# A change to a kernel

A Trainium2 kernel in raw Bass. Each change is traced through the code before it is run; then its result is given, and at the end why.

## The kernel

This version passes the check below. Parts that the changes do not touch are left out, as marked.

~~~python
from contextlib import ExitStack
import numpy as np
import concourse.bass as bass
from concourse import mybir
F32 = mybir.dt.float32
F32R = mybir.dt.float32r
I32 = mybir.dt.int32
ALU = mybir.AluOpType
ACT = mybir.ActivationFunctionType
AX = mybir.AxisListType
P = 128
B, S, D = 8, 512, 256
T = B * S
TILES = T // P
DC = D // P
BANK = 512
LAYERS, TAPS = 3, 4
# ... lines 18 to 23 left out
class Stage:
    def __init__(self, nc, ctx, tag):
        self.nc, self.ctx, self.tag, self.sems = nc, ctx, tag, []
        ctx.callback(self.close)
    def close(self):
        with self.nc.Block() as block:
            @block.gpsimd
            def _(pool):
                for sem in self.sems:
                    pool.sem_clear(sem)
    def sb(self, name, shape, dt=F32):
        return self.ctx.enter_context(self.nc.sbuf_tensor(f"{self.tag}_{name}", shape, dt))
    def ps(self, name, shape=(P, BANK), dt=F32):
# ... lines 37 to 51 left out
GB = B // PAIRS
UNITS = LAYERS * PAIRS
PAD = 4
def recurrent_layers(nc, xT, gate_w, cols, h_out):
    with ExitStack() as ctx:
        st = Stage(nc, ctx, "rec")
        H = st.sb("H", [P, DC, B, PAD + S])
        W = st.sb("W", [P, LAYERS, 3, DC, D])
        CV = st.sb("CV", [P, LAYERS, DC, COLS])
        LNA = st.sb("LNA", [P, LAYERS, DC, 4])
        floor = st.sb("floor", [P, S])
        mean_w = st.sb("mean_w", [P, P])
        eps = st.sb("eps", [P, 1])
        shape = [P, DC, GB, S]
        XC = [st.sb(f"XC{k}", shape) for k in range(2)]
        R = st.sb("R", shape)
        I = st.sb("I", shape)
# ... lines 69 to 71 left out
        M = st.sb("M", [P, DC, GB, S + 1])
        RT = [st.sb(f"RT{k}", shape) for k in range(2)]
        HS = [st.sb(f"HS{k}", shape) for k in range(2)]
        SQ = [st.sb(f"SQ{k}", [P, DC, S]) for k in range(2)]
        RS = [st.sb(f"RS{k}", [P, S]) for k in range(2)]
# ... lines 77 to 104 left out
        xv = xT.rearrange("(c p) (b s) -> p c b s", p=P, s=S)
        def where(u):
            return u // PAIRS, u % PAIRS
        @block.sync
        def _(sp):
            for g in range(PAIRS):
                for c in range(DC):
                    sp.dma_start(H[:, c, GB * g:GB * (g + 1), PAD:], xv[:, c, GB * g:GB * (g + 1)]).then_inc(s_x[g], 16)
# ... lines 113 to 117 left out
            hv = h_out.rearrange("(c p) (b s) -> p c b s", p=P, s=S)
            for g in range(PAIRS):
                sp.wait_ge(s_norm, DC * GB * ((LAYERS - 1) * PAIRS + g + 1))
                for c in range(DC):
                    sp.dma_start(hv[:, c, GB * g:GB * (g + 1)], H[:, c, GB * g:GB * (g + 1), PAD:]).then_inc(s_out, 16)
            sp.wait_ge(s_out, 16 * DC * PAIRS)
        @block.gpsimd
        def _(pool):
            nc.gpsimd.memset(H[:, :, :, 0:PAD], 0.0).then_inc(s_const, 1)
# ... lines 127 to 130 left out
            for u in range(UNITS):
# ... lines 132 to 134 left out
                nc.gpsimd.tensor_tensor(RT[u % 2][:], M[:, :, :, 1:], M[:, :, :, 0:S], ALU.subtract).then_inc(s_d, 1)
# ... lines 136 to 138 left out
        def _(act):
            own = Chain(act, s_act)
            def conv_start(u):
                l, g = where(u)
# ... lines 143 to 149 left out
                for c in range(DC):
                    nc.scalar.activation(XC[u % 2][:, c], H[:, c, GB * g:GB * (g + 1), PAD:], ACT.Identity,
                                         bias=CV[:, l, c, COL_CONV_B:COL_CONV_B + 1],
                                         scale=CV[:, l, c, TAPS - 1:TAPS]).then_inc(s_conv0, 1)
            def gates(u):
                l, g = where(u)
# ... lines 156 to 167 left out
            def squares_of_decay(u):
                l, g = where(u)
# ... lines 170 to 172 left out
                for c in range(DC):
                    nc.scalar.activation(A2[u % 2][:, c], R[:, c], ACT.Exp,
                                         scale=LNA[:, l, c, 2:3]).then_inc(s_a2, 1)
            def ratio_and_root(u):
                act.wait_ge(s_d, u + 1)
                nc.scalar.activation(RT[u % 2][:], RT[u % 2][:], ACT.Exp).then_inc(s_ratio, 1)
                act.wait_ge(s_v, u + 1)
                own.after(nc.scalar.activation(A2[u % 2][:], A2[u % 2][:], ACT.Ln, scale=-1.0))
                nc.scalar.activation(A2[u % 2][:], A2[u % 2][:], ACT.Exp, scale=0.5).then_inc(s_root, 1)
# ... lines 182 to 189 left out
            def rms(u):
                for b in range(GB):
# ... lines 192 to 196 left out
                    nc.scalar.activation(RS[n % 2][:], RS[n % 2][:], ACT.Exp, scale=-0.5).then_inc(s_rs, 1)
# ... lines 198 to 222 left out
        def _(pe):
            pe.wait_ge(s_w, 16 * 10)
            pe.wait_ge(s_const, 5)
            def gate_products(u):
                l, g = where(u)
                n = 2 * DC * GB * u
                for m in range(2):
                    for o in range(DC):
                        for b in range(GB):
# ... lines 232 to 236 left out
                            for k in range(DC):
                                mm = nc.tensor.matmul(gate_ps[(n - 1) % 2][:], W[:, l, m, k, o * P:(o + 1) * P],
                                                      XC[u % 2][:, k, b], start=(k == 0), stop=(k == DC - 1))
                            mm.then_inc(s_gate_mm, 1)
            def out_products(u):
                l, g = where(u)
# ... lines 243 to 245 left out
                for b in range(GB):
                    for o in range(DC):
                        for k in range(DC):
                            mm = nc.tensor.matmul(y_ps[b][o][:], W[:, l, 2, k, o * P:(o + 1) * P],
                                                  HS[u % 2][:, k, b], start=(k == 0), stop=(k == DC - 1))
                    mm.then_inc(s_out_mm, 1)
            def mean_squares(u):
                for b in range(GB):
# ... lines 254 to 256 left out
                    for k in range(DC):
                        mm = nc.tensor.matmul(ms_ps[b][:], mean_w[:], SQ[(GB * u + b) % 2][:, k],
                                              start=(k == 0), stop=(k == DC - 1))
                    mm.then_inc(s_ms, 1)
# ... lines 261 to 268 left out
        def _(dve):
            own = Chain(dve, s_dve)
            def conv(u):
                l, g = where(u)
                dve.wait_ge(s_conv0, DC * (u + 1))
                for tap in range(TAPS - 1):
                    if tap:
                        dve.wait_ge(s_dve, own.n)
                    for c in range(DC):
                        ins = nc.vector.scalar_tensor_tensor(
                            out=XC[u % 2][:, c], in0=H[:, c, GB * g:GB * (g + 1), PAD - 3 + tap:PAD - 3 + tap + S],
# ... lines 280 to 285 left out
            def decay(u):
                l, g = where(u)
# ... lines 288 to 313 left out
            def normalise(u):
                l, g = where(u)
                for b in range(GB):
                    n = GB * u + b
                    dve.wait_ge(s_rs, n + 1)
                    for o in range(DC):
                        nc.vector.scalar_tensor_tensor(out=H[:, o, GB * g + b, PAD:], in0=y_ps[b][o][:],
# ... lines 321 to 335 left out
QT = 4
# ... lines 337 to 339 left out
def join(nc, tag, x, ys, out, ident, *, yT=None, rms_w=None, affine=None, outT=None, router=None, logits=None):
    N = JOIN_BUFS
    with ExitStack() as ctx:
        st = Stage(nc, ctx, tag)
        X = [st.sb(f"X{k}", [P, QT, D]) for k in range(N)]
        Y = [st.sb(f"Y{k}", [P, QT, D]) for k in range(N)]
# ... lines 346 to 354 left out
        if rms_w is not None:
            YT = [st.sb(f"YT{k}", [P, DC, QT * P]) for k in range(2)]
# ... lines 357 to 361 left out
        if transposed:
            ZT = [st.sb(f"ZT{k}", [P, DC, QT * P]) for k in range(2)]
            z_ps = [st.ps(f"z{k}") for k in range(DC)]
        if router is not None:
            E = router.shape[1]
            WG = st.sb("WG", [P, DC, E])
# ... lines 368 to 396 left out
        def _(sp):
            def load(q):
# ... lines 399 to 406 left out
                sp.dma_start(X[q % N][:], tokens(x, q)).then_inc(s_x[q % N], 16)
# ... lines 408 to 446 left out
        def _(pe):
            def y_transposes(q):
                pe.wait_ge(s_yt_in[q % 2], 16 * (q // 2 + 1))
                for pair in range(QT // 2):
                    n = QT // 2 * q + pair
                    if n >= QT:
                        pe.wait_ge(s_y, 2 * (n - QT + 1))
                    for t in range(2):
                        j = 2 * pair + t
                        for c in range(DC):
                            at = t * D + c * P
                            mm = nc.tensor.transpose(y_ps[n % QT][:, at:at + P], YT[q % 2][:, c, j * P:(j + 1) * P], ident[:])
                    mm.then_inc(s_yt, 1)
            def z_transposes(q):
                pe.wait_ge(s_z, QT * (q + 1))
                for c in range(DC):
                    if q >= 1:
                        pe.wait_ge(s_zc, DC * (q - 1) + c + 1)
                    for j in range(QT):
                        mm = nc.tensor.transpose(z_ps[c][:, j * P:(j + 1) * P], Y[q % N][:, j, c * P:(c + 1) * P], ident[:])
                    mm.then_inc(s_zt, 1)
            def logit_products(q):
                pe.wait_ge(s_zc, DC * (q + 1))
                for j in range(QT):
                    for c in range(DC):
                        at = (QT * q + j) * E
                        mm = nc.tensor.matmul(L_ps[:, at:at + E], ZT[q % 2][:, c, j * P:(j + 1) * P], WG[:, c],
                                              start=(c == 0), stop=(c == DC - 1))
                mm.then_inc(s_lg, 1)
# ... lines 476 to 485 left out
        def _(act):
# ... lines 487 to 489 left out
            def inverse_root(dst, src, bias, scale, done):
                own.after(nc.scalar.activation(dst, src, ACT.Ln, bias=bias, scale=scale))
                nc.scalar.activation(dst, dst, ACT.Exp, scale=-0.5).then_inc(done, 1)
# ... lines 493 to 511 left out
            def copies(q):
# ... lines 513 to 516 left out
                for c in range(DC):
                    act.wait_ge(s_zt, DC * q + c + 1)
                    nc.scalar.copy(ZT[q % 2][:, c], z_ps[c][:]).then_inc(s_zc, 1)
# ... lines 520 to 527 left out
        def _(dve):
# ... lines 529 to 547 left out
            def add(q):
# ... lines 549 to 575 left out
                nc.vector.tensor_tensor(Y[k][:], X[k][:], Y[k][:], ALU.add).then_inc(s_sum, 1)
# ... lines 577 to 622 left out
def route(nc, tag, E, K, C, logits, bias, comb_out, TOK, TE, background=()):
    NT = slot_tiles(E, K)
    CAP = T // E
    with ExitStack() as ctx:
        st = Stage(nc, ctx, tag)
        big = [P, E, TILES]
        PR = st.sb("PR", big)
        V = st.sb("V", big)
        SEL = st.sb("SEL", big)
        OH = [st.sb(f"OH{k}", big) for k in range(K)]
# ... lines 633 to 652 left out
        SI = st.sb("SI", [P, K, TILES], I32)
        LO_I = st.sb("LO_I", [P, K, TILES], I32)
        HI_I = st.sb("HI_I", [P, K, TILES], I32)
        LO = st.sb("LO", [P, K, TILES])
        HI = st.sb("HI", [P, K, TILES])
        SF = st.sb("SF", [P, K, TILES])
# ... lines 659 to 681 left out
        TURNS = TILES * K // SLOTS_AT_ONCE
# ... lines 683 to 702 left out
        def _(act):
            act.wait_ge(s_sub, 1)
            nc.scalar.activation(LB[:], LB[:], ACT.Exp).then_inc(s_exp, 1)
        @block.tensor
        def _(pe):
# ... lines 708 to 717 left out
            if K == 1:
# ... lines 719 to 725 left out
            def fill(g, half, first=False, last=False):
                pe.wait_ge(s_oh, g + 1)
                for r in range(SLOTS_AT_ONCE):
                    pe.wait_ge(s_loh, g * SLOTS_AT_ONCE + (r + 1))
                    nc.tensor.matmul(tok_ps[:, 0:NT], LOH[half][:, r], HOH[half][:, r],
# ... lines 731 to 733 left out
            with pe.Fori(1, TURNS // 2 - 1) as h:
                for half in range(2):
                    fill(h * 2 + half, half)
# ... lines 737 to 739 left out
        def _(dve):
# ... lines 741 to 753 left out
            def best(values, out):
                after(v.tensor_reduce(m1[:], values[:].rearrange("p e j -> p j e"), AX.X, ALU.max))
                after(v.tensor_tensor(A[:], values[:], over_e(m1[:]), ALU.is_equal))
                after(v.tensor_tensor(A[:], A[:], WE[:].to_broadcast(big), ALU.mult))
                after(v.tensor_reduce(m2[:], A[:].rearrange("p e j -> p j e"), AX.X, ALU.max))
# ... lines 759 to 766 left out
            after(v.tensor_reduce(m1[:], src[:], AX.X, ALU.max))
            v.tensor_tensor(LB[:], src[:], m1[:].unsqueeze(2).to_broadcast([P, TILES, E]), ALU.subtract).then_inc(s_sub, 1)
            dve.wait_ge(s_exp, 1)
            after(v.tensor_reduce(m1[:], LB[:], AX.X, ALU.add))
            after(v.reciprocal(m2[:], m1[:]))
            after(v.tensor_tensor(PR[:], LB[:].rearrange("p j e -> p e j"), over_e(m2[:]), ALU.mult))
            if K == 1:
                after(v.memset(thr[:], 0))
                after(v.memset(bit[:], 1 << 29))
                with dve.Fori(0, 30) as i:
# ... lines 777 to 781 left out
                    v.tensor_reduce(cnt[:], A[:], AX.X, ALU.add).then_inc(s_mask, 1)
# ... lines 783 to 793 left out
                counted(v.tensor_reduce(cnt[:], SEL[:], AX.X, ALU.add))
# ... lines 795 to 800 left out
                after(v.tensor_reduce(m1[:], SEL[:].rearrange("p e j -> p j e"), AX.X, ALU.max))
                after(v.tensor_scalar(m2[:], m1[:], -1.0, 1.0, ALU.mult, ALU.add))
                after(v.tensor_tensor(SEL[:], SEL[:], over_e(m2[:]), ALU.max))
                after(v.tensor_tensor(V[:], PR[:], SEL[:], ALU.mult))
                after(v.scalar_tensor_tensor(out=flat(V), in0=flat(SEL), scalar=-1.0, in1=flat(V), op0=ALU.add, op1=ALU.add))
                best(V, OH[0])
                counted(v.tensor_copy(SEL[:], OH[0][:]))
                v.tensor_tensor(CB[:].rearrange("p j e -> p e j"), OH[0][:], PR[:], ALU.mult).then_inc(s_comb, 1)
            else:
                after(v.tensor_copy(V[:], PR[:]))
                for k in range(K):
                    best(V, OH[k])
                    after(v.scalar_tensor_tensor(out=flat(V), in0=flat(OH[k]), scalar=-2.0, in1=flat(V), op0=ALU.mult, op1=ALU.add))
                after(v.tensor_tensor(A[:], OH[0][:], OH[1][:], ALU.add))
                for k in range(2, K - 1):
                    after(v.tensor_tensor(A[:], A[:], OH[k][:], ALU.add))
                counted(v.tensor_tensor(SEL[:], A[:], OH[K - 1][:], ALU.add))
                after(v.tensor_tensor(CB[:].rearrange("p j e -> p e j"), SEL[:], PR[:], ALU.mult))
                after(v.tensor_reduce(m1[:], CB[:], AX.X, ALU.add))
# ... lines 820 to 829 left out
            for k in range(K):
                after(v.tensor_tensor(A[:], RANK[:], OH[k][:], ALU.mult))
                after(v.tensor_reduce(SF[:, k], A[:].rearrange("p e j -> p j e"), AX.X, ALU.add))
# ... lines 833 to 839 left out
            after(v.tensor_reduce(TES[:], TEF[:], AX.X, ALU.add))
            after(v.tensor_scalar(TE[:], TES[:], float(E - 1), None, ALU.min))
            def one_hots(g, half):
                if not isinstance(g, int) or g >= 2:
                    dve.wait_ge(s_free, SLOTS_AT_ONCE * (g - 1))
                hi = HI[:, 0, bass.ds(g * SLOTS_AT_ONCE, SLOTS_AT_ONCE)].unsqueeze(2) if K == 1 else HI[:, :, bass.ds(g, 1)]
                wide = [P, SLOTS_AT_ONCE, NT]
                v.tensor_tensor(HOH[half][:], C["iota"][:, 0:NT].unsqueeze(1).to_broadcast(wide), hi.to_broadcast(wide),
                                ALU.is_equal).then_inc(s_oh, 1)
                for r in range(SLOTS_AT_ONCE):
                    k, j = (0, bass.ds(g * SLOTS_AT_ONCE + r, 1)) if K == 1 else (r, bass.ds(g, 1))
                    v.tensor_scalar(LOH[half][:, r], C["iota"][:, 0:P], LO[:, k, j], C["token"][:, j],
# ... lines 852 to 854 left out
            with dve.Fori(1, TURNS // 2) as h:
                for half in range(2):
                    one_hots(h * 2 + half, half)
# ... lines 858 to 860 left out
F = 512
FC = F // P
W_EXPERT = DC * F
# ... lines 864 to 866 left out
def experts(nc, tag, E, K, xe, TOK, TE, W1, W2, w_loaded, ident, outs, biases=None):
    NT = slot_tiles(E, K)
    R = SLOTS_AT_ONCE
    with ExitStack() as ctx:
        st = Stage(nc, ctx, tag)
        IDG = [st.sb(f"IDG{r}", [P, 1], I32) for r in range(R)]
        IDS = [st.sb(f"IDS{r}", [P, 1], I32) for r in range(R)]
        XG = [st.sb(f"XG{r}", [P, D + E]) for r in range(R)]
        XT = [st.sb(f"XT{r}", [P, DC, P]) for r in range(2)]
        HB = [st.sb(f"HB{r}", [P, F]) for r in range(2)]
        HT = [st.sb(f"HT{r}", [P, FC, P]) for r in range(2)]
        Y = [st.sb(f"Y{r}", [P, D]) for r in range(R)]
# ... lines 879 to 907 left out
        def _(sp):
# ... lines 909 to 911 left out
            if K > 1:
# ... lines 913 to 917 left out
        def _(pool):
# ... lines 919 to 929 left out
            def scatter(n, r, g):
                if K > 1:
# ... lines 932 to 936 left out
                nc.gpsimd.indirect_dma_start(out=outs[r % len(outs)], out_offset=bass.IndirectOffsetOnAxis(ap=IDS[r][:], axis=0),
                                             in_=Y[r][:], in_offset=None, bounds_check=last_token, oob_is_err=False,
                                             compute_op=ALU.add if K > 1 else ALU.bypass).then_inc(s_sc[r % 2], 16)
# ... lines 940 to 945 left out
            if K > 1:
# ... lines 947 to 959 left out
        def _(pe):
            def x_transposes(n, r, lap):
                pe.wait_ge(s_xg[r], (lap + 1) * 16)
                wait(pe, s_xt, n - 1)
                for c in range(DC):
                    mm = nc.tensor.transpose(xt_ps[r % 2][:, c * P:(c + 1) * P], XG[r][:, c * P:(c + 1) * P], ident[:])
                mm.then_inc(s_xt_mm, 1)
            def hidden(n, r):
# ... lines 968 to 970 left out
                for c in range(DC):
                    mm = nc.tensor.matmul(h_ps[r % 2][:], XT[r % 2][:, c], W1[:, bass.ds(e * W_EXPERT + c * F, F)],
                                          start=(c == 0), stop=(c == DC - 1))
                mm.then_inc(s_h_mm, 1)
            def hidden_transposes(n, r):
                pe.wait_ge(s_h, n + 1)
                wait(pe, s_ht, n - 1)
                for f in range(FC):
                    mm = nc.tensor.transpose(ht_ps[r % 2][:, f * P:(f + 1) * P], HB[r % 2][:, f * P:(f + 1) * P], ident[:])
                mm.then_inc(s_ht_mm, 1)
            def rows(n, r):
# ... lines 982 to 984 left out
                for f in range(FC):
                    mm = nc.tensor.matmul(y_ps[r % 2][:], HT[r % 2][:, f], W2[:, bass.ds(e * W_EXPERT + f * D, D)],
                                          start=(f == 0), stop=(f == FC - 1))
                mm.then_inc(s_y_mm, 1)
# ... lines 989 to 1007 left out
        def _(act):
            act.preload_act_table_set("gelu_and_others")
            def x_copy(n, r):
                act.wait_ge(s_xt_mm, n + 1)
                wait(act, s_h_mm, n - 1)
                nc.scalar.copy(XT[r % 2][:].rearrange("p c t -> p (c t)"), xt_ps[r % 2][:]).then_inc(s_xt, 1)
# ... lines 1014 to 1021 left out
            def gate(n, r, g):
# ... lines 1023 to 1030 left out
                nc.scalar.activation(Y[r][:], src[:], ACT.Copy, scale=XG[r][:, bass.ds(e + D, 1)]).then_inc(s_y, 1)
# ... lines 1032 to 1080 left out
H = 16
DH = D // H
KC = S // P
SCALE = float(D) ** -0.5
HG = 4
NGROUPS = B * H // HG
VW = DH + 1
REL_A, REL_B = S // H + 8 * (KC - 1), 2 * H - 1
def projections(nc, xT, wq, wk, wv, qk, V):
    with ExitStack() as ctx:
        st = Stage(nc, ctx, "prj")
        W = st.sb("W", [P, 3, DC, D])
        X = [st.sb(f"X{k}", [P, DC, S]) for k in range(2)]
        HI = [st.sb(f"HI{k}", [P, 2, DC, S], F32R) for k in range(2)]
        LO = [st.sb(f"LO{k}", [P, 2, DC, S], F32R) for k in range(2)]
# ... lines 1096 to 1108 left out
        def _(sp):
            for m, w in enumerate((wq, wk, wv)):
                sp.dma_start(W[:, m], w.rearrange("(c p) o -> p c o", p=P)).then_inc(s_w, 16)
            def store(b):
                for part, (tile, ready) in enumerate(((HI, s_hi), (LO, s_lo))):
                    sp.wait_ge(ready, NP * (b + 1))
                    for m in range(2):
                        dst = qk[m, part].rearrange("(c p) t -> p c t", p=P)[:, :, b * S:(b + 1) * S]
                        sp.dma_start(dst, tile[b % 2][:, m].bitcast(F32)).then_inc(s_st[b % 2], 16)
            for b in range(B):
# ... lines 1119 to 1121 left out
                sp.dma_start(X[b % 2][:], xT.rearrange("(c p) t -> p c t", p=P)[:, :, b * S:(b + 1) * S]).then_inc(s_x[b % 2], 16)
                if b >= 1:
                    store(b - 1)
            store(B - 1)
            for k in range(2):
                sp.wait_ge(s_st[k], 64 * B // 2)
        @block.gpsimd
        def _(pool):
            nc.gpsimd.memset(V[:, :, :, DH:VW], 1.0)
        @block.tensor
        def _(pe):
            pe.wait_ge(s_w, 48)
            for b in range(B):
                pe.wait_ge(s_x[b % 2], 16 * (b // 2 + 1))
                for m in range(2):
                    for o in range(DC):
# ... lines 1138 to 1141 left out
                        for c in range(DC):
                            mm = nc.tensor.matmul(qk_ps[n][:], W[:, m, c, o * P:(o + 1) * P], X[b % 2][:, c],
                                                  start=(c == 0), stop=(c == DC - 1))
                        mm.then_inc(s_qk, 1)
                for half in range(2):
                    if b >= 1:
                        pe.wait_ge(s_v, 2 * (b - 1) + half + 1)
                    for j in range(2):
                        at = (2 * half + j) * P
                        for c in range(DC):
                            mm = nc.tensor.matmul(v_ps[half][:, j * D:(j + 1) * D], X[b % 2][:, c, at:at + P], W[:, 2, c],
                                                  start=(c == 0), stop=(c == DC - 1))
                    mm.then_inc(s_vmm, 1)
        @block.scalar
        def _(act):
            for b in range(B):
                if b >= 2:
                    act.wait_ge(s_st[b % 2], 64 * (b // 2))
                for n in range(NP):
                    act.wait_ge(s_qk, NP * b + n + 1)
                    nc.scalar.copy(HI[b % 2][:, n // DC, n % DC], qk_ps[n][:]).then_inc(s_hi, 1)
                for half in range(2):
                    act.wait_ge(s_vmm, 2 * b + half + 1)
                    tile = b * KC + 2 * half
                    nc.scalar.copy(V[:, tile:tile + 2, :, 0:DH],
                                   v_ps[half][:].rearrange("p (j h d) -> p j h d", j=2, h=H)).then_inc(s_v, 1)
        @block.vector
        def _(dve):
            for b in range(B):
                if b >= 2:
                    dve.wait_ge(s_st[b % 2], 64 * (b // 2))
                for n in range(NP):
                    dve.wait_ge(s_hi, NP * b + n + 1)
                    nc.vector.tensor_tensor(LO[b % 2][:, n // DC, n % DC], qk_ps[n][:],
                                            HI[b % 2][:, n // DC, n % DC].bitcast(F32), ALU.subtract).then_inc(s_lo, 1)
def relative_part(nc, rel, V, ident, out, background=()):
    with ExitStack() as ctx:
        st = Stage(nc, ctx, "rel")
        G = st.sb("G", [P, REL_A, REL_B])
        VB = st.sb("VB", [P, KC, H, B, DH])
        O = [st.sb(f"O{k}", [P, S]) for k in range(2)]
        OUT = st.sb("OUT", [P, TILES, D])
        o_ps = [st.ps(f"o_ps{k}") for k in range(2)]
        t_ps = [st.ps(f"t_ps{k}") for k in range(2)]
        s_g = st.sem("table_loaded")
        s_vb = st.sem("values_ready")
        s_mm = st.sem("product")
        s_o = st.sem("product_copied")
        s_t = st.sem("transposed")
        s_c = st.sem("tokens_ready")
        s_st = st.sem("stored")
        block = ctx.enter_context(nc.Block())
        @block.sync
        def _(sp):
            sp.dma_start(G[:], rel).then_inc(s_g, 16)
            sp.wait_ge(s_c, H)
            sp.dma_start(out.rearrange("(j p) d -> p j d", p=P), OUT[:]).then_inc(s_st, 16)
            sp.wait_ge(s_st, 16)
        @block.gpsimd
        def _(pool):
            for dst, src, loaded in background:
                pool.dma_start(dst, src).then_inc(loaded, 16)
            v = V[:].rearrange("p (b k) h w -> p k h b w", k=KC)
            for kc in range(KC):
                nc.gpsimd.tensor_copy(VB[:, kc], v[:, kc, :, :, 0:DH]).then_inc(s_vb, 1)
        @block.tensor
        def _(pe):
            pe.wait_ge(s_g, 16)
            for h in range(H + 1):
                if h < H:
                    if h >= 2:
                        pe.wait_ge(s_o, h - 1)
                    for kc in range(KC):
                        a0, b0 = 8 * (KC - 1 - kc), H - 1 - h
                        if h == 0:
                            pe.wait_ge(s_vb, kc + 1)
                        mm = nc.tensor.matmul(o_ps[h % 2][:], VB[:, kc, h].rearrange("p b d -> p (b d)"),
                                              G[:, a0:a0 + S // H, b0:b0 + H], start=(kc == 0), stop=(kc == KC - 1))
                    mm.then_inc(s_mm, 1)
                if h >= 1:
                    g = h - 1
                    pe.wait_ge(s_o, g + 1)
                    if g >= 2:
                        pe.wait_ge(s_c, g - 1)
                    for qc in range(KC):
                        mm = nc.tensor.transpose(t_ps[g % 2][:, qc * P:(qc + 1) * P], O[g % 2][:, qc * P:(qc + 1) * P], ident[:])
                    mm.then_inc(s_t, 1)
        @block.scalar
        def _(act):
            for h in range(H):
                act.wait_ge(s_mm, h + 1)
                if h >= 2:
                    act.wait_ge(s_t, h - 1)
                nc.scalar.copy(O[h % 2][:], o_ps[h % 2][:]).then_inc(s_o, 1)
        @block.vector
        def _(dve):
            for h in range(H):
                dve.wait_ge(s_t, h + 1)
# ... lines 1240 to 1245 stand in the diff
        st = Stage(nc, ctx, "att")
        Q = [st.sb(f"Q{k}", [P, HG, S], F32R) for k in range(STACKS)]
        K = [st.sb(f"K{k}", [P, HG, S], F32R) for k in range(STACKS)]
# ... lines 1249 to 1255 stand in the diff
        OUT = [st.sb(f"OUT{k}", [P, KC, D]) for k in range(2)]
        s_ps = [st.ps(f"s_ps{k}") for k in range(2)]
        st_ps = [st.ps(f"st_ps{k}", (P, 2 * BANK)) for k in range(2)]
        o_ps = st.ps("o_ps")
        x_ps = st.ps("x_ps")
        s_zero = st.sem("stacks_zeroed")
        s_set = st.sem("stacks_set")
        s_ld = [st.sem(f"stack_loaded{k}") for k in range(STACKS)]
        s_rel = [st.sem(f"rel_loaded{k}") for k in range(2)]
        s_smm = st.sem("scores")
        s_mx = st.sem("maximum_ready")
        s_mt = st.sem("maxima_transposed")
        s_mh = st.sem("maxima_high")
        s_ml = st.sem("maxima_low")
        s_mr = [st.dge_sem(f"maxima_stacked{k}") for k in range(STACKS)]
        s_stm = st.sem("scores_T")
        s_p = st.sem("weights_ready")
        s_pv = st.sem("head_summed")
        s_ot = st.sem("sums_copied")
        s_otr = st.sem("sums_transposed")
        s_o = st.sem("group_out")
        s_dve = st.sem("dve_chain")
        s_st = [st.dge_sem(f"stored{k}") for k in range(2)]
        block = ctx.enter_context(nc.Block())
        LOADS = 7 * 16
        def where(n):
            return n // (H // HG), n % (H // HG)
        def load(eng, n):
            b, g = where(n)
            k = n % STACKS
            if n >= STACKS:
                eng.wait_ge(s_stm, 2 * HG * (n - STACKS + 1))
            def rows(m, part):
                return qk[m, part, g * HG * DH:(g + 1) * HG * DH, b * S:(b + 1) * S].rearrange("(h d) s -> d h s", d=DH)
            for i, (pq, pk) in enumerate(((0, 0), (1, 0), (0, 1))):
                eng.dma_start(Q[k][i * DH:(i + 1) * DH].bitcast(F32), rows(0, pq)).then_inc(s_ld[k], 16)
                eng.dma_start(K[k][i * DH:(i + 1) * DH].bitcast(F32), rows(1, pk)).then_inc(s_ld[k], 16)
            eng.dma_start(Q[k][ROW_M:ROW_M + 2].bitcast(F32), Q[k][ROW_M + 2:ROW_M + 4].bitcast(F32)).then_inc(s_ld[k], 16)
        def tokens(a, b):
            return a.rearrange("(j p) d -> p j d", p=P)[:, KC * b:KC * (b + 1), :]
        @block.sync
        def _(sp):
            sp.wait_ge(s_set, 2 * STACKS + 2)
            for n in range(NGROUPS + 1):
                if n < NGROUPS:
                    load(sp, n)
                    b, g = where(n)
                    if g == 0:
                        if b >= 2:
                            sp.wait_ge(s_st[b % 2], 16 * (b // 2))
                        sp.dma_start(OUT[b % 2][:], tokens(rel_out, b)).then_inc(s_rel[b % 2], 16)
        @block.gpsimd
        def _(pool):
            for k in range(STACKS):
                nc.gpsimd.memset(Q[k][:].bitcast(F32), 0.0).then_inc(s_set, 1)
                nc.gpsimd.memset(K[k][:].bitcast(F32), 0.0).then_inc(s_zero, 1)
            pool.wait_ge(s_zero, STACKS)
            for k in range(STACKS):
                nc.gpsimd.memset(K[k][32:64].bitcast(F32), -1.0).then_inc(s_set, 1)
            def store(b):
                pool.wait_ge(s_o, H // HG * (b + 1))
                pool.dma_start(tokens(out, b), OUT[b % 2][:]).then_inc(s_st[b % 2], 16)
            for n in range(NGROUPS):
                k = n % STACKS
                for row, (tile, ready) in enumerate(((MH, s_mh), (ML, s_ml))):
                    pool.wait_ge(ready, n + 1)
                    pool.dma_start(Q[k][ROW_M + row:ROW_M + row + 1].bitcast(F32), tile[n % 2][:].bitcast(F32)).then_inc(s_mr[k], 16)
                b, g = where(n)
                if b >= 1 and g == H // HG - 1:
                    store(b - 1)
            store(B - 1)
            for k in range(2):
# ... lines 1328 to 1343 stand in the diff
                    pe.wait_ge(s_o, n - 2)
# ... lines 1345 to 1402 stand in the diff
            def high(n):
                act.wait_ge(s_mt, n + 1)
# ... lines 1405 to 1443 stand in the diff
                x = x_ps[:].rearrange("p (k h w) -> p k h w", k=KC, h=HG)
                own.after(nc.vector.reciprocal(RC[n % 2][:], x[:, :, :, DH:VW]))
                ins = nc.vector.tensor_tensor(TMP[n % 2][:], x[:, :, :, 0:DH], RC[n % 2][:].to_broadcast([P, KC, HG, DH]), ALU.mult)
                own.after(ins)
                dve.wait_ge(s_rel[b % 2], 16 * (b // 2 + 1))
                o = OUT[b % 2][:, :, g * HG * DH:(g + 1) * HG * DH]
                nc.vector.tensor_tensor(o, o, TMP[n % 2][:].rearrange("p k h d -> p k (h d)"), ALU.add).then_inc(s_o, 1)
# ... lines 1451 to 1471 stand in the diff
    for e in range(E):
        if W1 is not None:
            loads.append((W1[:, e * W_EXPERT:(e + 1) * W_EXPERT].rearrange("p (c f) -> p c f", c=DC),
                          w1[e].rearrange("(c p) f -> p c f", p=P), loaded))
        if W2 is not None:
            loads.append((W2[:, e * W_EXPERT:(e + 1) * W_EXPERT].rearrange("p (c f) -> p c f", c=FC),
                          w2[e].rearrange("(c p) f -> p c f", p=P), loaded))
    return loads
def two_layers(nc, xT, x, gate_w, cols, norm_out_w, wg0, w1_0, w2_0, wq, wk, wv, rel, gamma, beta,
               router_w, router_b, w1_1, b1, w2_1, b2, out):
    E0, E1, K1 = w1_0.shape[0], w1_1.shape[0], 4
    def dram(name, shape):
        return nc.dram_tensor(name, shape, F32).ap()
    hT = dram("recurrent_T", (D, T))
    x1 = dram("x1", (T, D + E0))
    moe0 = dram("moe0", (T, D))
    x2 = dram("x2", (T, D))
    x2T = dram("x2_T", (D, T))
    qk = dram("qk_pairs", (2, 2, D, T))
    att_rel = dram("attention_bias_part", (T, D))
    att = dram("attention", (T, D))
    x3 = dram("x3", (T, D + E1))
    moe1 = [dram(f"moe1_{k}", (T, D)) for k in range(2)]
    whole = ExitStack()
    s_ident, s_patterns, s_w0, s_w1 = (whole.enter_context(nc.semaphore(name)) for name in (
        "ident_zeroed", "patterns_set", "experts0_loaded", "experts1_loaded"))
    with ExitStack() as ctx:
        def sb(c, name, shape, dt=F32):
            return c.enter_context(nc.sbuf_tensor(name, shape, dt))
        NT0, NT1 = slot_tiles(E0, 1), slot_tiles(E1, K1)
        ident = sb(ctx, "ident", [P, P])
        C = {"iota": sb(ctx, "iota", [P, max(NT0, NT1)]), "token": sb(ctx, "token", [P, TILES]),
             "ones": sb(ctx, "ones", [P, P]), "below": sb(ctx, "below", [P, P])}
        TOK = sb(ctx, "TOK", [P, NT1], I32)
        TE = sb(ctx, "TE", [1, NT1], I32)
        identity(nc, ident, s_ident)
        constants(nc, C, s_patterns)
        recurrent_layers(nc, xT, gate_w, cols, hT)
        with ExitStack() as layer:
            W1, W2 = (sb(layer, f"W{k}_0", [P, E0 * W_EXPERT]) for k in (1, 2))
            logits = sb(layer, "logits0", [P, TILES, E0])
            join(nc, "n0", x, None, x1[:, 0:D], ident, yT=hT, rms_w=norm_out_w, router=wg0, logits=logits)
            route(nc, "r0", E0, 1, C, logits, None, x1[:, D:], TOK[:, 0:NT0], TE[:, 0:NT0],
                  expert_loads(W1, W2, w1_0, w2_0, E0, s_w0))
            experts(nc, "f0", E0, 1, x1, TOK, TE, W1, W2, [(s_w0, 32 * E0)], ident, [moe0])
        W1 = sb(ctx, "W1_1", [P, E1 * W_EXPERT])
        join(nc, "n1", x1[:, 0:D], [moe0], x2, ident, outT=x2T)
        with ExitStack() as layer:
            V = sb(layer, "V", [P, TILES, H, VW])
            projections(nc, x2T, wq, wk, wv, qk, V)
            relative_part(nc, rel, V, ident, att_rel, expert_loads(W1, None, w1_1, w2_1, E1, s_w1))
            attention(nc, qk, V, ident, att_rel, att)
        W2 = sb(ctx, "W2_1", [P, E1 * W_EXPERT])
        with ExitStack() as layer:
            logits = sb(layer, "logits1", [P, TILES, E1])
            join(nc, "n2", x2, [att], x3[:, 0:D], ident, affine=(1e-3, gamma, beta), router=router_w, logits=logits)
            route(nc, "r1", E1, K1, C, logits, router_b, x3[:, D:], TOK, TE, expert_loads(None, W2, w1_1, w2_1, E1, s_w1))
        experts(nc, "f1", E1, K1, x3, TOK, TE, W1, W2, [(s_w1, 32 * E1)], ident, moe1, (b1, b2))
    join(nc, "n3", x3[:, 0:D], moe1, out, None)
    whole.close()
def kernel(**inputs):
    import numpy as _np
    import concourse.bacc as _bacc
    from concourse import mybir as _mybir
    from concourse.bass_utils import run_bass_kernel_spmd as _run
    a = {k: _np.asarray(v) for k, v in inputs.items()}
    def channels(name):
        return a[name].reshape(LAYERS, DC, P, -1).transpose(2, 0, 1, 3)
    x = a["L0_attn_x"].reshape(T, D)
    gate_w = _np.stack([a["L0_attn_wr_w"], a["L0_attn_wi_w"], a["L0_attn_wo_w"]], 1).transpose(0, 1, 3, 2)
    cols = _np.concatenate([channels("L0_attn_" + n) for n in ("conv_w", "conv_b", "wr_b", "wi_b", "log_a", "norm_w")], -1)
    table = a["L1_attn_rel_table"]
    cc = _np.arange(P // H)[:, None, None]
    ra = _np.arange(REL_A)[None, :, None] - 8 * (KC - 1)
    rb = _np.arange(REL_B)[None, None, :] - (H - 1)
    position = _np.clip(S // H * rb + cc - ra + S - 1, 0, table.shape[0] - 1)
    rel = table[position].transpose(0, 3, 1, 2).reshape(P, REL_A, REL_B)
    arrays = {
        "xT": x.T, "x": x, "gate_w": gate_w, "cols": cols.reshape(P, -1), "norm_out_w": a["L0_attn_norm_out_w"],
        "wg0": a["L0_ffn_Wg"], "w1_0": a["L0_ffn_W1"], "w2_0": a["L0_ffn_W2"],
# ... lines 1552 to 1565 left out
    return r.results[0]["out"].reshape(B, S, D)
~~~

## The check

Each version is built for the chip and then run in the instruction-level simulator with its race detector on. The run must end, and the outputs must be finite and agree with the reference within bounds. A version can fail by a data race, a semaphore race, a deadlock, NaN or inf, wrong values, a read of memory that it has not written, or a refusal by the build. The simulator fills memory that was never written with NaN and refuses most reads of bytes that still belong to an earlier tile.

## Change 1, to the kernel above

~~~diff
--- before.py
+++ after.py
@@ -1240,6 +1240,8 @@
                 nc.vector.tensor_copy(OUT[:, :, h * DH:(h + 1) * DH].rearrange("p (b k) d -> p k b d", k=KC),
                                       t_ps[h % 2][:].rearrange("p (k b d) -> p k b d", k=KC, b=B)).then_inc(s_c, 1)
 STACKS = 3
+HEADS = B * H
+LEAD = HG + 2
 ROW_M = 3 * DH
 def attention(nc, qk, V, ident, rel_out, out):
     with ExitStack() as ctx:
@@ -1249,7 +1251,7 @@
         MX = [st.sb(f"MX{k}", [P, KC, HG]) for k in range(2)]
         MH = [st.sb(f"MH{k}", [HG, S], F32R) for k in range(2)]
         ML = [st.sb(f"ML{k}", [HG, S], F32R) for k in range(2)]
-        PT = [st.sb(f"PT{k}", [P, KC, S]) for k in range(3)]
+        PT = [st.sb(f"PT{k}", [P, KC, S]) for k in range(4)]
         OT = [st.sb(f"OT{k}", [P, S]) for k in range(2)]
         RC = [st.sb(f"RC{k}", [P, KC, HG, 1]) for k in range(2)]
         TMP = [st.sb(f"TMP{k}", [P, KC, HG, DH]) for k in range(2)]
@@ -1328,16 +1330,16 @@
                 pool.wait_ge(s_st[k], 16 * B // 2)
         @block.tensor
         def _(pe):
-            def scores(n, h):
+            def scores(i, qc):
+                n, h = i // HG, i % HG
                 k = n % STACKS
-                if h == 0:
+                if h == 0 and qc == 0:
                     pe.wait_ge(s_ld[k], LOADS * (n // STACKS + 1))
-                for qc in range(KC):
-                    i = (n * HG + h) * KC + qc
-                    if i >= 2:
-                        pe.wait_ge(s_mx, i - 1)
-                    nc.tensor.matmul(s_ps[i % 2][:], Q[k][:, h, qc * P:(qc + 1) * P], K[k][:, h],
-                                     start=True, stop=True).then_inc(s_smm, 1)
+                m = i * KC + qc
+                if m >= 2:
+                    pe.wait_ge(s_mx, m - 1)
+                nc.tensor.matmul(s_ps[m % 2][:], Q[k][:, h, qc * P:(qc + 1) * P], K[k][:, h],
+                                 start=True, stop=True).then_inc(s_smm, 1)
             def maxima(n):
                 pe.wait_ge(s_mx, HG * KC * (n + 1))
                 if n >= 3:
@@ -1345,58 +1347,63 @@
                 for qc in range(KC):
                     mm = nc.tensor.transpose(x_ps[0:HG, qc * P:(qc + 1) * P], MX[n % 2][:, qc], ident[:])
                 mm.then_inc(s_mt, 1)
-            def scores_T(n, h):
+            def scores_T(i, half):
+                n, h = i // HG, i % HG
                 k = n % STACKS
-                if h == 0:
+                if h == 0 and half == 0:
                     pe.wait_ge(s_mr[k], 32 * (n // STACKS + 1))
-                for half in range(2):
-                    i = (n * HG + h) * 2 + half
-                    if i >= 2:
-                        pe.wait_ge(s_p, i - 1)
-                    for j in range(2):
-                        kc = 2 * half + j
-                        mm = nc.tensor.matmul(st_ps[half][:, j * BANK:(j + 1) * BANK], K[k][:, h, kc * P:(kc + 1) * P],
-                                              Q[k][:, h], start=True, stop=True)
-                    mm.then_inc(s_stm, 1)
-            def sums(n, h):
-                b, g = where(n)
-                i = n * HG + h
-                pe.wait_ge(s_p, 2 * (i + 1))
-                if h == 0 and n >= 1:
-                    pe.wait_ge(s_ot, n)
-                for kc in range(KC):
-                    mm = nc.tensor.matmul(o_ps[32 * h:32 * h + VW], V[:, b * KC + kc, g * HG + h], PT[i % 3][:, kc],
+                m = 2 * i + half
+                if m >= 2:
+                    pe.wait_ge(s_p, m - 1)
+                for j in range(2):
+                    kc = 2 * half + j
+                    mm = nc.tensor.matmul(st_ps[half][:, j * BANK:(j + 1) * BANK], K[k][:, h, kc * P:(kc + 1) * P],
+                                          Q[k][:, h], start=True, stop=True)
+                mm.then_inc(s_stm, 1)
+            def sums(pair, kc):
+                if kc == 0:
+                    pe.wait_ge(s_p, 4 * (pair + 1))
+                    n = 2 * pair // HG
+                    if 2 * pair % HG == 0 and n >= 1:
+                        pe.wait_ge(s_ot, n)
+                for i in (2 * pair, 2 * pair + 1):
+                    n, h = i // HG, i % HG
+                    b, g = where(n)
+                    mm = nc.tensor.matmul(o_ps[32 * h:32 * h + VW], V[:, b * KC + kc, g * HG + h], PT[i % 4][:, kc],
                                           start=(kc == 0), stop=(kc == KC - 1))
-                mm.then_inc(s_pv, 1)
+                if kc == KC - 1:
+                    mm.then_inc(s_pv, 1)
             def sums_T(n):
                 pe.wait_ge(s_ot, n + 1)
                 last = min(n + 3, NGROUPS)
                 pe.wait_ge(s_mh, last)
                 pe.wait_ge(s_ml, last)
+                if n >= NGROUPS - 2:
+                    pe.wait_ge(s_o, n)
                 for qc in range(KC):
                     mm = nc.tensor.transpose(x_ps[:, qc * P:(qc + 1) * P], OT[n % 2][:, qc * P:(qc + 1) * P], ident[:])
                 mm.then_inc(s_otr, 1)
             pe.wait_ge(s_set, 2 * STACKS + 2)
-            for n in range(2):
-                for h in range(HG):
-                    scores(n, h)
-                maxima(n)
-                pe.wait_ge(s_ml, n + 1)
-                pe.wait_ge(s_mh, n + 1)
-            for n in range(NGROUPS):
-                for h in range(HG):
-                    if n + 2 < NGROUPS:
-                        scores(n + 2, h)
-                    scores_T(n, h)
-                    if h == 1 and n >= 1:
+            for i in range(LEAD):
+                for qc in range(KC):
+                    scores(i, qc)
+                if i == HG:
+                    maxima(0)
+            for i in range(HEADS):
+                n, h = i // HG, i % HG
+                for slot in range(4):
+                    if i + LEAD < HEADS:
+                        scores(i + LEAD, slot)
+                    if slot % 2 == 0:
+                        scores_T(i, slot // 2)
+                    elif i >= 2:
+                        sums(i // 2 - 1, 2 * (i % 2) + slot // 2)
+                    if h == 2 and slot == 0 and n + 1 < NGROUPS:
+                        maxima(n + 1)
+                    if h == 3 and slot == 2 and n >= 1:
                         sums_T(n - 1)
-                    if h >= 1:
-                        sums(n, h - 1)
-                    elif n >= 1:
-                        sums(n - 1, HG - 1)
-                if n + 2 < NGROUPS:
-                    maxima(n + 2)
-            sums(NGROUPS - 1, HG - 1)
+            for kc in range(KC):
+                sums(HEADS // 2 - 1, kc)
             sums_T(NGROUPS - 1)
         @block.scalar
         def _(act):
@@ -1405,39 +1412,40 @@
                 if n >= 2:
                     act.wait_ge(s_mr[(n - 2) % STACKS], 32 * ((n - 2) // STACKS + 1))
                 nc.scalar.copy(MH[n % 2][:], x_ps[0:HG]).then_inc(s_mh, 1)
+            def sums_copy(n):
+                act.wait_ge(s_pv, HG // 2 * (n + 1))
+                if n >= 2:
+                    act.wait_ge(s_otr, n - 1)
+                nc.scalar.copy(OT[n % 2][:], o_ps[:]).then_inc(s_ot, 1)
             high(0)
-            high(1)
-            for n in range(NGROUPS):
-                for h in range(HG):
-                    for half in range(2):
-                        i = (n * HG + h) * 2 + half
-                        act.wait_ge(s_stm, i + 1)
-                        if i >= 6:
-                            act.wait_ge(s_pv, i // 2 - 2)
-                        nc.scalar.activation(PT[i // 2 % 3][:, 2 * half:2 * half + 2].rearrange("p k s -> p (k s)"), st_ps[half][:],
-                                             ACT.Exp, scale=SCALE).then_inc(s_p, 1)
-                if n + 2 < NGROUPS:
-                    high(n + 2)
+            for i in range(HEADS):
+                n, h = i // HG, i % HG
+                for half in range(2):
+                    act.wait_ge(s_stm, 2 * i + half + 1)
+                    if i >= 4:
+                        act.wait_ge(s_pv, (i - 4) // 2 + 1)
+                    nc.scalar.activation(PT[i % 4][:, 2 * half:2 * half + 2].rearrange("p k s -> p (k s)"), st_ps[half][:],
+                                         ACT.Exp, scale=SCALE).then_inc(s_p, 1)
+                    if h == 2 and half == 0 and n >= 1:
+                        sums_copy(n - 1)
+                if h == 2 and n + 1 < NGROUPS:
+                    high(n + 1)
+            sums_copy(NGROUPS - 1)
         @block.vector
         def _(dve):
             own = Chain(dve, s_dve)
-            def maxima(n, h):
-                if h == 0 and n >= 2:
+            def maximum(i, qc):
+                n, h = i // HG, i % HG
+                if h == 0 and qc == 0 and n >= 2:
                     dve.wait_ge(s_mt, n - 1)
-                for qc in range(KC):
-                    i = (n * HG + h) * KC + qc
-                    dve.wait_ge(s_smm, i + 1)
-                    nc.vector.tensor_reduce(MX[n % 2][:, qc, h:h + 1], s_ps[i % 2][:], AX.X, ALU.max).then_inc(s_mx, 1)
+                m = i * KC + qc
+                dve.wait_ge(s_smm, m + 1)
+                nc.vector.tensor_reduce(MX[n % 2][:, qc, h:h + 1], s_ps[m % 2][:], AX.X, ALU.max).then_inc(s_mx, 1)
             def low(n):
                 dve.wait_ge(s_mh, n + 1)
                 if n >= 2:
                     dve.wait_ge(s_mr[(n - 2) % STACKS], 32 * ((n - 2) // STACKS + 1))
                 nc.vector.tensor_tensor(ML[n % 2][:], x_ps[0:HG], MH[n % 2][:].bitcast(F32), ALU.subtract).then_inc(s_ml, 1)
-            def sums_copy(n):
-                dve.wait_ge(s_pv, HG * (n + 1))
-                if n >= 2:
-                    dve.wait_ge(s_otr, n - 1)
-                nc.vector.tensor_copy(OT[n % 2][:], o_ps[:]).then_inc(s_ot, 1)
             def close(n):
                 b, g = where(n)
                 dve.wait_ge(s_otr, n + 1)
@@ -1451,21 +1459,20 @@
             nc.vector.memset(o_ps[:], 0.0).then_inc(s_set, 1)
             nc.vector.memset(x_ps[:], 0.0).then_inc(s_set, 1)
             dve.wait_ge(s_set, 2 * STACKS + 2)
-            for n in range(2):
-                for h in range(HG):
-                    maxima(n, h)
-                low(n)
-            for n in range(NGROUPS):
-                for h in range(HG):
-                    if n + 2 < NGROUPS:
-                        maxima(n + 2, h)
-                    if h == 0 and n >= 1:
-                        sums_copy(n - 1)
-                    if h == 1 and n >= 1:
-                        close(n - 1)
-                if n + 2 < NGROUPS:
-                    low(n + 2)
-            sums_copy(NGROUPS - 1)
+            for i in range(LEAD):
+                for qc in range(KC):
+                    maximum(i, qc)
+                    if i == HG and qc == KC - 1:
+                        low(0)
+            for i in range(HEADS):
+                n, h = i // HG, i % HG
+                for qc in range(KC):
+                    if i + LEAD < HEADS:
+                        maximum(i + LEAD, qc)
+                    if h == 3 and qc == 0 and n + 1 < NGROUPS:
+                        low(n + 1)
+                if h == 3 and n >= 1:
+                    close(n - 1)
             close(NGROUPS - 1)
 def expert_loads(W1, W2, w1, w2, E, loaded):
     loads = []
~~~

### Trace

1. The diff, hunk by hunk.
 - Constants: HEADS = 8·16 = 128 and LEAD = 6.
 - PT grows from 3 to 4 buffers (+8 KiB per partition).
 - PE `scores`, `scores_T` and `sums` are cut into single slots. `sums` runs per head pair, so s_pv counts pairs.
 - `sums_T` gains a s_o wait for the last two groups.
 - The PE prologue and main loop are reordered. The prologue waits on s_ml and s_mh are gone.
 - ACT takes `sums_copy` (o_ps to OT) from DVE. `high` moves to h == 2.
 - DVE: `maximum` is per slot, `low` sits at h == 3 after qc 0, and `close` at the end of h == 3.

2. Space. The attention stage in bytes: Q and K 49152, MX 128, MH and ML 8192, PT 32768, OT 4096, RC 128, TMP 2048, OUT 8192, in all 104704. V adds 34816. W1_1 is 4096·E1, and E1 is not printed. Later W1_1 and W2_1 live together at 8192·E1, which already passes; that rules out E1 = 32. At E1 = 16 the sum is 205056 plus about 3.5 KiB of constants, against the about 208 KiB the Trainium skill (SBUF) leaves usable. That fits. PSUM tiles are unchanged: 2 + 4 + 1 + 1 = 8 banks.

3. Prologue. PE issues heads 0 to 4, m = 0..19, each waiting s_mx ≥ m−1. `maxima(0)` needs s_mx ≥ 16, and DVE does 20 maxima before `low(0)`. ACT's `high(0)` needs s_mt 1, DVE then needs s_mh 1. Head 5 has m = 22 waiting s_mx ≥ 21, which comes after `low(0)`, whose producer `maxima(0)` was already issued. No cycle.

4. Do the removed prologue waits expose x_ps? `maxima(1)` is at i = 2, slot 0, and overwrites x_ps[0:4]. Before it, `scores_T(0,0)` waits s_mr[0] ≥ 32. The pool issues those DMAs only after `pool.wait_ge(ready, n + 1)` on both s_mh and s_ml, so both readers of group 0 have finished. `maxima(2)` at i = 6 follows `scores_T(4,0)`, which waits s_mr[1] ≥ 32, hence s_mh and s_ml ≥ 2. The suspicion closes on those s_mr waits.

5. x_ps in the middle, group n. `maxima(n+1)` at i = 4n+2 waits s_o ≥ n−1 when n+1 ≥ 3, so `close(n−2)` has finished. `sums_T(n−1)` at i = 4n+3, slot 2, waits s_mh and s_ml ≥ n+2, so `high(n+1)` and `low(n+1)` have finished. In the middle `sums_T(n)` gets `close(n−1)` from the earlier `maxima(n+2)`, which waits s_o ≥ n. For n = 30 and 31 there is no such maxima, and the new `pe.wait_ge(s_o, n)` gives 30 and 31. `close(29)` ends DVE's i = 123, before PE needs it at i = 127; `close(30)` ends i = 127, before the final `sums_T(31)`.

6. Can group n's waits form a circle? At i = 4n+2, PE slot 0 issues `scores_T(i,0)`, then `maxima(n+1)` needing s_mx ≥ 16(n+2). Head 4n+7 was scored at i = 4n+1 and reduced there by DVE. Slot 1's `sums(2n,0)` needs s_p ≥ 8n+4, the exps through head 4n+1, and s_ot ≥ n. ACT does exp (4n+2, half 0), then `sums_copy(n−1)`, which needs s_pv ≥ 2n. Pair 2n−1 ended at PE's i = 4n+1, slot 3. So s_ot comes without slot 1. Then slot 2 gives half 1, ACT runs `high(n+1)`, and DVE's `low(n+1)` after maximum (4n+9, 0) follows, its score being from slot 0 of i = 4n+3. PE slot 2 there needs s_mx through that maximum plus s_ml ≥ n+2. `close(n−1)` needs s_otr ≥ n from the same slot. PE's next blocking score, slot 2 of i = 4n+4, needs a maximum after that close. Nothing turns back.

7. Exp weights. Head i writes PT[i % 4], last read by pair (i−4)//2, and waits s_pv ≥ (i−4)//2+1: for i = 4 and 5 that is 1, for i = 127 it is 62. Pair 0 runs at i = 2 and 3, pair 61 at i = 124 and 125. Reads wait s_p ≥ 4(pair+1), both halves of both heads. Last pair 63 waits 256 = 2·128. The s_pv increment sits on the second head's last matmul, and matmuls complete in program order by the Trainium skill (TensorE).

8. Does interleaving two heads spoil accumulation? Heads h and h+1 write `o_ps[32 * h:32 * h + VW]`, 17 partitions, each in its own quadrant, both open in one bank. The Trainium skill (PSUM) says first_mm clears the bank only on the quadrants written, and groups in different quadrants are independent. Contraction is 128 rows for both, so no separate row tiles write the bank.

9. o_ps and OT after the move to ACT. ACT reads o_ps after s_pv ≥ 2(n+1), both pairs of group n. PE's next first write waits s_ot ≥ n+1 at pair 2(n+1), and the second pair follows in order. So no PE write meets the read. Unwritten rows hold the DVE memset, ordered by PE's s_set wait ahead of s_pv. OT[n % 2] reuse waits s_otr ≥ n−1, that is `sums_T(n−2)`. ACT reading PSUM and writing fp32 SBUF is legal.

10. Stacks and MX. Scores reach head i+6, so at i = 4n+2 they touch group n+2 while group n is in use: three stacks. `load(n+2)` waits s_stm ≥ 8n, met after i = 4n−1. The split `scores` waits s_ld at h = 0, qc = 0 once per group. Row ROW_M is rewritten only after s_ml, when all the group's scores have been reduced. MX[n % 2] is rewritten from i = 4n−6 after s_mt ≥ n−1, and `maxima(n−2)` is at i = 4n−10. MH and ML keep their s_mr waits.

11. Pool and SP. At n = 4b+3 `store(b−1)` needs s_o ≥ 4b, from `close(4b−1)` at i = 16b+3, before the next group's stacking is needed. SP's s_st wait before OUT's load needs an earlier store, whose own s_o wait is already met by then. No stall becomes permanent.

12. Tail. Scores end at i = 121, `maxima(31)` at i = 122 needs s_mx 512, and `low(31)` is at i = 123. `sums_copy(31)` needs s_pv 64, given by the trailing pair 63. Then `sums_T(31)` and `close(31)` finish.

13. Weighing: no fault was found. The riskiest new access is PE overwriting x_ps, shared by maxima and sums, without the old prologue waits; the s_mr wait, the s_mh and s_ml waits in `sums_T`, and the new s_o wait close it. The forecast is a pass, with the unprinted E1 as a small remaining doubt.

Verdict before the run: it passes the check (chance of passing: 90 in 100).

### Result

The version passed the check.

## Why change 1 passed

A near version failed with a data race:

~~~text
PsumBankConflict: PSUM bank conflict (core 0): PE WRITE(att_x_ps) and the earlier DVE READ(att_x_ps) both use PSUM bank 7, partitions 0-31, and nothing orders them: the earlier instruction is DVE instruction #1529 and engine PE is only synchronized with DVE instructions through #1527.
Prior Instruction I-11482 : DVE TensorTensor wait:S[att_dve_chain]>=59 out=[dt.float32@att_TMP1_set:[[256, 128], [1, 256]]] in=[dt.float32@att_x_ps_set:[[512, 128], [32, 16], [1, 16]], dt.float32@att_RC1_set:[[16, 128], [1, 16], [0, 16]]] op=AluOpType.mult  update:S[att_dve_chain]++1
[cut]
~~~

From that version to this one:

~~~diff
--- before.py
+++ after.py
@@ -1379,5 +1379,5 @@
                 pe.wait_ge(s_mh, last)
                 pe.wait_ge(s_ml, last)
-                if n == NGROUPS - 1:
+                if n >= NGROUPS - 2:
                     pe.wait_ge(s_o, n)
                 for qc in range(KC):
~~~

The bank most exposed is `x_ps`, which holds both the transposed maxima and the transposed sums. PE must not overwrite it while DVE's `close` still reads it.

For most groups an unchanged line in `maxima` keeps the order: `maxima(n+2)` waits `pe.wait_ge(s_o, n - 2)` in its own index, that is s_o ≥ n, before `sums_T(n)` is issued. The last `maxima` is for group 31, so it covers `sums_T(29)` and nothing later. `sums_T(30)` and `sums_T(31)` have no such call ahead of them, and `if n >= NGROUPS - 2: pe.wait_ge(s_o, n)` gives them 30 and 31.

The near version had `if n == NGROUPS - 1:`, so `sums_T(30)` lacked the wait. Its message names a PE write to `att_x_ps` against the DVE `TensorTensor` that reads `att_x_ps` with `att_RC1` into `att_TMP1`. That is the multiply in `close` of an odd group, which fits `close(29)`. PE was synchronized only through DVE #1527, and the read is #1529. The PE instruction is cut, but the changed line adds a wait to `sums_T(30)` alone and the version then passes, so that is the write.

The rule is the message's: one PSUM bank, the same partitions, two engines, nothing ordering them. The Trainium skill (PSUM) states the same hazard.

On a chip. No chip run of this version is shown, and a pass in the simulator leaves that open.

The trace in hindsight. The forecast was right, and step 5 decided it: it found that groups 30 and 31 have no later `maxima` and that the new wait gives 30 and 31.

Step 10 is right in "at i = 4n+2 they touch group n+2 while group n is in use": head i+6 is then 4n+8, the first head of group n+2, so that holds. Its "MX[n % 2] is rewritten from i = 4n−6" also recounts right.

Step 10 is false in "Row ROW_M is rewritten only after s_ml": the pool's loop pairs row 0 with `s_mh`, so ROW_M is rewritten after s_mh ≥ n+1, and only ROW_M + 1 waits for s_ml. Its conclusion stands, since `high` waits s_mt, which `maxima` gives only after all the group's scores have been reduced.

Step 2 rests on E1, which is not printed; the pass settles the space doubt. Step 6's claim of no cycle is settled for the simulator as well.

To carry over. When a PSUM bank is shared by two uses and one use's wait protects the other, check the last trips, where the protecting call is no longer issued, and confirm that a wait there names the last reader.
